# A change to a kernel

A Trainium2 kernel in Tile for eight cores. Each change is traced through the code before it is run; then its result is given, and at the end why.

## The inputs

From the reference program:

~~~python
kernel_name = 'mk_adaln_d1_jaxref_r4_d3448b'
~~~

The reference program's inputs, by name, type and shape, before any split over the cores:

~~~text
L0_attn_x: bfloat16 [2, 4096, 256]
L0_attn_f_in_proj: bfloat16 [1024, 256]
L0_attn_f_conv_w: bfloat16 [512, 1, 4]
L0_attn_f_conv_b: bfloat16 [512]
L0_attn_f_x_proj: bfloat16 [96, 512]
L0_attn_f_dt_w: bfloat16 [512, 64]
L0_attn_f_dt_b: bfloat16 [512]
L0_attn_f_A_log: bfloat16 [512, 16]
L0_attn_f_D: bfloat16 [512]
L0_attn_f_out_proj: bfloat16 [256, 512]
L0_attn_b_in_proj: bfloat16 [1024, 256]
L0_attn_b_conv_w: bfloat16 [512, 1, 4]
L0_attn_b_conv_b: bfloat16 [512]
L0_attn_b_x_proj: bfloat16 [96, 512]
L0_attn_b_dt_w: bfloat16 [512, 64]
L0_attn_b_dt_b: bfloat16 [512]
L0_attn_b_A_log: bfloat16 [512, 16]
L0_attn_b_D: bfloat16 [512]
L0_attn_b_out_proj: bfloat16 [256, 512]
L0_attn_ln_g: bfloat16 [256]
L0_attn_ln_b: bfloat16 [256]
L0_ffn_w1_w: bfloat16 [1024, 256]
L0_ffn_w1_s: bfloat16 [1024]
L0_ffn_w2_w: bfloat16 [1024, 256]
L0_ffn_w2_s: bfloat16 [1024]
L0_ffn_h1_w: bfloat16 [1024, 1024]
L0_ffn_h1_s: bfloat16 [1024]
L0_ffn_h2_w: bfloat16 [1024, 1024]
L0_ffn_h2_s: bfloat16 [1024]
L0_ffn_w3_w: bfloat16 [256, 1024]
L0_ffn_w3_s: bfloat16 [256]
L0_c: bfloat16 [2, 256]
L0_wmod: bfloat16 [256, 1536]
~~~

## The kernel

This version passes the check below.

~~~python
from concourse import mybir
import concourse.bass as bass
from concourse.kernels.custom_comms.mesh import tile_mesh_allgather_device, tile_mesh_alltoall_device
F = mybir.dt.float32
BF = mybir.dt.bfloat16
ACT = mybir.ActivationFunctionType
ALU = mybir.AluOpType
ALLC = ("core_a", "core_b", "hbm")
GROUPS = [list(range(8))]
EPS = 1e-5
NCH = 8
T = 512
def input_shard_spec():
    s = {
        "L0_attn_x": ("core_a", None, None),
        "L0_c": ("core_a", None),
        "L0_ffn_w3_w": (None, ALLC),
    }
    for n in ("w1", "w2", "h1", "h2"):
        s[f"L0_ffn_{n}_w"] = (ALLC, None)
        s[f"L0_ffn_{n}_s"] = (ALLC,)
    return s
def kernel(tc, ins, outs):
    nc = tc.nc
    V, S, G, SP = nc.vector, nc.scalar, nc.gpsimd, nc.sync
    class Counted:
        cols = 0.0
        def matmul(self, out, lhsT, rhs, **k):
            n = 1
            for d in rhs.shape[1:]:
                n *= d
            self.cols += n * rhs.shape[0] / 128
            return nc.tensor.matmul(out, lhsT, rhs, **k)
    PE = Counted()
    ins = {k: v[(slice(None),) * len(v.shape)] for k, v in ins.items()}
    out = outs[0]
    x_in = ins["L0_attn_x"][0].rearrange("(n p) m -> n p m", p=128)
    pid_sp = SP.partition_id()
    dir_sp = (pid_sp // 2) % 2
    half_sp = pid_sp % 2
    k_sp = pid_sp % 4
    pid_v = V.partition_id()
    dir_v = (pid_v // 2) % 2
    pid_a = S.partition_id()
    dir_a = (pid_a // 2) % 2
    base_a = (pid_a // 4) * 4
    from contextlib import ExitStack
    es = ExitStack()
    with es:
        pool = lambda name, bufs, **k: es.enter_context(tc.tile_pool(name=name, bufs=bufs, **k))
        cst = pool("cst", 1)
        dram = pool("dram", 1, space=bass.MemoryType.DRAM)
        dramr = pool("dramr", 2, space=bass.MemoryType.DRAM)
        w1 = pool("w1", 1)
        w2 = pool("w2", 2)
        w3 = pool("w3", 3)
        w4 = pool("w4", 4)
        wa = pool("wa", 4)
        psd = pool("psd", 2, space=bass.MemoryType.PSUM)
        psy = pool("psy", 1, space=bass.MemoryType.PSUM)
        psg = pool("psg", 3, space=bass.MemoryType.PSUM)
        def gbank(name="pg"):
            return psg.tile([128, 512], F, name=name, tag="pg")
        xin = {}
        def load_x(c):
            xt = w2.tile([128, 4, 256], BF, name="xt")
            for k in range(4):
                ti = 4 * c + k
                SP.dma_start(out=xt[:, k, :], in_=x_in[bass.ds(dir_sp * (31 - 2 * ti) + ti, 1)].rearrange("n p m -> (n p) m"))
            xin[c] = xt
        cT = cst.tile([128, 2], BF, name="cT")
        wmod = cst.tile([128, 2, 1536], BF, name="wmod")
        stg = cst.tile([128, 8, 22 * 128], BF, name="stg", tag="wall")
        sf = stg[:].rearrange("p a b -> p (a b)")
        s_ip = sf[:, 0:4096].rearrange("p (k m) -> p k m", m=256)
        s_op = sf[:, 4096:6144].rearrange("p (d h b c) -> p d h b c", d=2, h=2, b=2)
        s_xp = sf[:, 6144:7168].rearrange("p (k c) -> p k c", c=128)
        s_dw = sf[:, 7168:7680].rearrange("p (k r) -> p k r", r=64)
        s_al = sf[:, 7680:7808].rearrange("p (k r) -> p k r", r=16)
        s_cw = sf[:, 7808:7840].rearrange("p (k r) -> p k r", r=4)
        s_cb = sf[:, 7840:7848].rearrange("p (k r) -> p k r", r=1)
        s_db = sf[:, 7848:7856].rearrange("p (k r) -> p k r", r=1)
        s_D = sf[:, 7856:7864].rearrange("p (k r) -> p k r", r=1)
        W = lambda n, i: ins[f"L0_attn_{'fb'[i]}_{n}"]
        SP.dma_start(out=cT[:], in_=ins["L0_c"].rearrange("o (b p) -> p (o b)", p=128))
        for i in range(2):
            S.dma_start(out=s_ip[:, 8 * i:8 * i + 4, :], in_=W("in_proj", i)[0:512, :].rearrange("(h p) m -> p h m", p=128))
        wmod_in = ins["L0_wmod"].rearrange("(b p) e -> p b e", p=128)
        SP.dma_start(out=wmod[:, :, 0:512], in_=wmod_in[:, :, 0:512])
        for i in range(2):
            S.dma_start(out=s_cw[:, 4 * i:4 * i + 4, :], in_=W("conv_w", i).rearrange("(h p) o k -> p h (o k)", p=128))
        load_x(0)
        for i in range(2):
            S.dma_start(out=s_xp[0:96, 4 * i:4 * i + 4, :], in_=W("x_proj", i).rearrange("r (h c) -> r h c", c=128))
            SP.dma_start(out=s_ip[:, 8 * i + 4:8 * i + 8, :], in_=W("in_proj", i)[512:1024, :].rearrange("(h p) m -> p h m", p=128))
        for i in range(2):
            S.dma_start(out=s_cb[:, 4 * i:4 * i + 4, :], in_=W("conv_b", i).rearrange("(h p o) -> p h o", p=128, o=1))
            SP.dma_start(out=s_dw[:, 4 * i:4 * i + 4, :], in_=W("dt_w", i).rearrange("(h p) r -> p h r", p=128))
        for i in range(2):
            S.dma_start(out=s_db[:, 4 * i:4 * i + 4, :], in_=W("dt_b", i).rearrange("(h p o) -> p h o", p=128, o=1))
            SP.dma_start(out=s_al[:, 4 * i:4 * i + 4, :], in_=W("A_log", i).rearrange("(h p) r -> p h r", p=128))
            SP.dma_start(out=s_D[:, 4 * i:4 * i + 4, :], in_=W("D", i).rearrange("(h p o) -> p h o", p=128, o=1))
        load_x(1)
        SP.dma_start(out=wmod[:, :, 512:1536], in_=wmod_in[:, :, 512:1536])
        for i in range(2):
            for b in range(2):
                SP.dma_start(out=s_op[:, i, :, b, :], in_=W("out_proj", i)[128 * b:128 * b + 128, :].rearrange("p (h c) -> p h c", c=256))
        I = cst.tile([128, 128], BF, name="I")
        IJ = cst.tile([128, 2, 128], BF, name="IJ")
        P = cst.tile([128, 128], BF, name="P")
        mask = cst.tile([128, 32], BF, name="mask")
        G.memset(IJ[:], 1.0)
        G.affine_select(out=IJ[:, 0, :], in_=IJ[:, 0, :], compare_op=ALU.is_equal, fill=0.0, base=0, pattern=[[-1, 128]], channel_multiplier=1)
        G.affine_select(out=IJ[:, 1, :], in_=IJ[:, 1, :], compare_op=ALU.is_equal, fill=0.0, base=-127, pattern=[[1, 128]], channel_multiplier=1)
        V.tensor_copy(I[:], IJ[:, 0, :])
        V.tensor_copy(P[:], IJ[:, bass.ds(dir_v, 1), :].rearrange("p a b -> p (a b)"))
        J = IJ[:, 1, :]
        V.tensor_reduce(out=mask[:], in_=IJ[:, 0, :].rearrange("p (q j) -> p j q", q=4), op=ALU.max, axis=mybir.AxisListType.X)
        half_v = pid_v % 2
        ipx = w3.tile([128, 4, 256], BF, name="ipx", tag="h")
        ipz = w3.tile([128, 2, 256], BF, name="ipz", tag="hc")
        xp = w3.tile([96, 4, 128], BF, name="xp", tag="hc")
        dw = cst.tile([128, 2, 64], BF, name="dw")
        al = cst.tile([128, 2, 16], BF, name="al")
        opw = w3.tile([128, 512], BF, name="opw", tag="hc")
        o4 = dir_v * 4 + half_v * 2
        r4 = dir_v * 4 + 2 - half_v * 2
        o8 = dir_v * 8 + half_v * 2
        r8 = dir_v * 8 + 2 - half_v * 2
        own4 = bass.ds(o4, 2)
        oth4 = bass.ds(r4, 2)
        nh = cst.tile([128, 4], F, name="nh")
        G.memset(nh[:], -0.5)
        xns = {}
        def rstd(var_ap, n, eps, name):
            ve = w2.tile([128, 4], F, name="ve_" + name)
            V.tensor_scalar_add(ve[:, 0:n], var_ap, eps)
            rs = w2.tile([128, 4], F, name="rs_" + name)
            G.tensor_tensor(rs[:, 0:n], ve[:, 0:n], nh[:, 0:n], ALU.pow)
            return rs
        def norm(c):
            xt = xin.pop(c)
            st = w2.tile([128, 4, 6], F, name="st")
            mv = w2.tile([128, 4, 2], F, name="mv")
            for k in range(4):
                V.bn_stats(st[:, k, :], xt[:, k, :])
                if k == 1:
                    yield
            for k in range(4):
                V.bn_aggr(mv[:, k, :], st[:, k, :])
            rs = rstd(mv[:, :, 1], 4, EPS, "p")
            yield
            nm = w2.tile([128, 4], F, name="nm")
            if c >= 2:
                V.scalar_tensor_tensor(nm[:], mv[:, :, 0], -1.0, rs[:], ALU.mult, ALU.mult)
            xn = xns[c] = w1.tile([128, 4, 256], BF, name="xn")
            for k in range(4):
                if c < 2:
                    V.tensor_scalar(xn[:, k, :], xt[:, k, :], mv[:, k, 0:1], rs[:, k:k + 1], ALU.subtract, ALU.mult)
                else:
                    S.activation(xn[:, k, :], xt[:, k, :], ACT.Identity, bias=nm[:, k:k + 1], scale=rs[:, k:k + 1])
            if c + 2 < NCH:
                load_x(c + 2)
            yield
        for _ in norm(0):
            pass
        csf = cst.tile([128, 2], F, name="csf")
        S.activation(csf[:], cT[:], ACT.Silu)
        csp = cst.tile([128, 3, 2], BF, name="csp")
        r1 = cst.tile([128, 2], F, name="r1")
        r2 = cst.tile([128, 2], F, name="r2")
        V.tensor_copy(csp[:, 0], csf[:])
        V.tensor_sub(r1[:], csf[:], csp[:, 0])
        V.tensor_copy(csp[:, 1], r1[:])
        V.tensor_sub(r2[:], r1[:], csp[:, 1])
        V.tensor_copy(csp[:, 2], r2[:])
        modp = cst.tile([128, 4, 2], F, name="modp")
        def mods(i0):
            pm = gbank()
            for i in (i0, i0 + 1):
                v = (1, 0, 4, 3)[i]
                for mb in range(2):
                    n = 0
                    for part in range(3):
                        for kb in range(2):
                            PE.matmul(pm[:, i * 2 + mb:i * 2 + mb + 1], wmod[:, kb, v * 256 + mb * 128:v * 256 + mb * 128 + 128], csp[:, part, kb:kb + 1], start=(n == 0), stop=(n == 5))
                            n += 1
            V.tensor_copy(modp[:, i0:i0 + 2, :].rearrange("p a b -> p (a b)"), pm[:, 2 * i0:2 * i0 + 4])
            V.tensor_scalar_add(modp[:, i0:i0 + 1, :], modp[:, i0:i0 + 1, :], 1.0)
        mods(0)
        CA, SA, CB, SB = (lambda mb, i=i: modp[:, i, mb:mb + 1] for i in range(4))
        cwf = cst.tile([128, 16], F, name="cwf")
        cw3 = cwf[:].rearrange("p (k r) -> p k r", r=4)
        V.tensor_copy(cw3[:, 0:2], s_cw[:, own4, :])
        V.tensor_copy(cw3[:, 2:4], s_cw[:, oth4, :])
        V.tensor_copy(ipx[:, 0:2], s_ip[:, bass.ds(o8, 2), :])
        V.tensor_copy(ipx[:, 2:4], s_ip[:, bass.ds(r8, 2), :])
        dg = wa.tile([128, 16, 128], BF, name="dg", tag="a")
        for i in range(16):
            (V if i % 4 else G).tensor_scalar_mul(dg[:, i, :], I[:], cwf[:, i:i + 1])
        cbf = cst.tile([128, 4], F, name="cbf")
        V.tensor_copy(cbf[:, 0:2].unsqueeze(2), s_cb[:, own4, :])
        V.tensor_copy(cbf[:, 2:4].unsqueeze(2), s_cb[:, oth4, :])
        Wt = cst.tile([128, 4, 2, 512], BF, name="Wt")
        for tap in range(4):
            for mb in range(2):
                pw = gbank()
                for g in range(4):
                    PE.matmul(pw[:, g * 128:(g + 1) * 128], ipx[:, g, mb * 128:(mb + 1) * 128], dg[:, g * 4 + tap, :], start=True, stop=True)
                if mb == 0:
                    V.tensor_copy(Wt[:, tap, mb, :], pw[:])
                else:
                    S.copy(Wt[:, tap, mb, :], pw[:])
        dbDf = cst.tile([128, 2, 2], F, name="dbDf")
        Wz = cst.tile([128, 2, 256], BF, name="Wz")
        xpA = cst.tile([128, 4, 96], BF, name="xpA")
        dwT = cst.tile([64, 2, 128], BF, name="dwT")
        opT = cst.tile([128, 2, 256], BF, name="opT")
        Aneg = cst.tile([128, 32], F, name="Aneg")
        dD = cst.tile([128, 2, 128], BF, name="dD")
        def prep_rest():
            V.tensor_copy(xp[:, 0:2], s_xp[0:96, own4, :])
            V.tensor_copy(xp[:, 2:4], s_xp[0:96, oth4, :])
            V.tensor_copy(ipz[:], s_ip[:, bass.ds(o8 + 4, 2), :])
            V.tensor_copy(dw[:], s_dw[:, own4, :])
            V.tensor_copy(dbDf[:, 0, :].unsqueeze(2), s_db[:, own4, :])
            V.tensor_copy(dbDf[:, 1, :].unsqueeze(2), s_D[:, own4, :])
            V.tensor_copy(al[:], s_al[:, own4, :])
            V.tensor_copy(opw[:].unsqueeze(1), s_op.rearrange("p d h b c -> p (d h) (b c)")[:, bass.ds(dir_v * 2 + half_v, 1), :])
            pw = gbank()
            for mb in range(2):
                for g in range(2):
                    PE.matmul(pw[:, mb * 256 + g * 128:mb * 256 + (g + 1) * 128], ipz[:, g, mb * 128:(mb + 1) * 128], I[:], start=True, stop=True)
            V.tensor_copy(Wz[:].rearrange("p a b -> p (a b)"), pw[:])
            pw = gbank()
            pw4 = pw[:, 0:384].rearrange("p (g c) -> p g c", g=4)
            for g in range(4):
                PE.matmul(pw4[:, g, :], xp[:, g, :], I[0:96, 0:96], start=True, stop=True)
            V.tensor_copy(xpA[:], pw4)
            pw = gbank()
            for g in range(2):
                PE.matmul(pw[0:64, g * 128:(g + 1) * 128], dw[:, g, :], I[:], start=True, stop=True)
            V.tensor_copy(dwT[:].rearrange("p a b -> p (a b)"), pw[0:64, 0:256])
            pw = gbank()
            for g in range(2):
                for mb in range(2):
                    PE.matmul(pw[:, g * 256 + mb * 128:g * 256 + (mb + 1) * 128], opw[:, mb * 256 + g * 128:mb * 256 + (g + 1) * 128], I[:], start=True, stop=True)
            V.tensor_copy(opT[:].rearrange("p a b -> p (a b)"), pw[:])
            for g in range(2):
                V.tensor_scalar_mul(dD[:, g, :], I[:], dbDf[:, 1, g:g + 1])
        halo = cst.tile([128, 2, 3], BF, name="halo")
        G.memset(halo[:], 0.0)
        hl = cst.tile([128, 2, 16], F, name="hl")
        V.memset(hl[:], 0.0)
        send = cst.tile([128, 8, 256], BF, name="send")
        G.memset(send[:], 0.0)
        wown = cst.tile([128, 22 * 128], BF, name="wown", tag="ev")
        wall = cst.tile([128, 8, 22 * 128], BF, name="wall")
        modb = cst.tile([128, 4, 256], F, name="modb")
        def prep_ffn():
            wn = {}
            for n, cols in (("w1", 256), ("w2", 256), ("h1", 1024), ("h2", 1024)):
                t = (w2 if cols == 1024 else w1).tile([128, cols], BF, name=f"nat_{n}", tag={"w1": "xn2_0", "w2": "xn2_1"}.get(n, "hA"))
                SP.dma_start(out=t[:], in_=ins[f"L0_ffn_{n}_w"])
                s1 = cst.tile([128, 1], BF, name=f"s_{n}")
                SP.dma_start(out=s1[:], in_=ins[f"L0_ffn_{n}_s"].rearrange("(p o) -> p o", o=1))
                s1f = cst.tile([128, 1], F, name=f"sf_{n}")
                V.tensor_copy(s1f[:], s1[:])
                d = cst.tile([128, 128], BF, name=f"d_{n}")
                V.tensor_scalar_mul(d[:], I[:], s1f[:])
                wn[n] = (t, d)
            t3 = cst.tile([128, 2, 128], BF, name="nat_w3")
            SP.dma_start(out=t3[:], in_=ins["L0_ffn_w3_w"].rearrange("(b p) k -> p b k", p=128))
            s3 = cst.tile([128, 2], BF, name="s_w3")
            SP.dma_start(out=s3[:], in_=ins["L0_ffn_w3_s"].rearrange("(b p) -> p b", p=128))
            s3f = cst.tile([128, 2], F, name="sf_w3")
            V.tensor_copy(s3f[:], s3[:])
            d3 = cst.tile([128, 2, 128], BF, name="d_w3")
            for b in range(2):
                V.tensor_scalar_mul(d3[:, b, :], I[:], s3f[:, b:b + 1])
            blocks = []
            for n, nb in (("w1", 2), ("w2", 2), ("h1", 8), ("h2", 8)):
                t, d = wn[n]
                blocks += [(t[:, k * 128:(k + 1) * 128], d[:]) for k in range(nb)]
            blocks += [(t3[:, b, :], d3[:, b, :]) for b in range(2)]
            yield
            for i0 in range(0, 22, 4):
                bl = blocks[i0:i0 + 4]
                pw = gbank()
                for i, (l, r) in enumerate(bl):
                    PE.matmul(pw[:, i * 128:(i + 1) * 128], l, r, start=True, stop=True)
                yield
                S.copy(wown[:, i0 * 128:(i0 + len(bl)) * 128], pw[:, 0:len(bl) * 128])
            mods(2)
            yield
            tile_mesh_allgather_device(tc, wall[:], wown[:], "R P F -> S P R F", replica_groups=GROUPS, stream="w")
            yield
            csb = cst.tile([128, 3, 2, 128], BF, name="csb", tag="recv4")
            V.tensor_copy(csb[:], csp[:].unsqueeze(3).broadcast_to([128, 3, 2, 128]))
            lnt = w2.tile([128, 2, 256], BF, name="lnt", tag="th")
            for i, n in enumerate(("ln_g", "ln_b")):
                SP.dma_start(out=lnt[:, i, :], in_=ins[f"L0_attn_{n}"].rearrange("(o m) -> o m", o=1).broadcast_to([128, 256]))
            def bc(v):
                pw = gbank()
                n = 0
                for part in range(3):
                    for kb in range(2):
                        PE.matmul(pw[:, 0:256], csb[:, part, kb, :], wmod[:, kb, v * 256:(v + 1) * 256], start=(n == 0), stop=(n == 5))
                        n += 1
                return pw
            def gate(pw, dst):
                sg = w1.tile([128, 256], F, name="sg", tag="t2")
                ab = w2.tile([128, 256], F, name="ab", tag="x1_0")
                V.tensor_scalar(sg[:], pw[:, 0:256], 0.0, 2.0, ALU.is_ge, ALU.mult)
                V.tensor_scalar_add(sg[:], sg[:], -1.0)
                V.tensor_mul(ab[:], sg[:], pw[:, 0:256])
                V.scalar_tensor_tensor(dst, ab[:], 0.25, sg[:], ALU.max, ALU.mult)
            ga = w1.tile([128, 256], F, name="ga", tag="d2")
            pw = bc(2)
            yield
            gate(pw, ga[:])
            pw = bc(5)
            yield
            gate(pw, modb[:, 3, :])
            yield
            V.tensor_mul(modb[:, 0, :], ga[:], lnt[:, 0, :])
            pw = bc(1)
            yield
            V.scalar_tensor_tensor(modb[:, 1, :], pw[:, 0:256], 1.0, ga[:], ALU.add, ALU.mult)
            pw = bc(0)
            yield
            V.tensor_add(modb[:, 2, :], pw[:, 0:256], lnt[:, 1, :])
            V.tensor_mul(modb[:, 2, :], modb[:, 2, :], ga[:])
            yield
            for r in range(8):
                G.tensor_mul(wall[:, r, 20 * 128:22 * 128], wall[:, r, 20 * 128:22 * 128], modb[:, 3, :])
                yield
        ch = {}
        def prologue(c):
            d = ch[c] = {}
            xn = xns.pop(c)
            hT = w1.tile([128, 2, 3 + T], BF, name="hT")
            S.copy(hT[:, :, 0:3], halo[:])
            pts = []
            for mb in range(2):
                pt = gbank()
                pts.append(pt)
                for k in range(4):
                    PE.matmul(pt[:, k * 128:(k + 1) * 128], xn[:, k, mb * 128:(mb + 1) * 128], P[:], start=True, stop=True)
            yield
            for mb in range(2):
                S.activation(hT[:, mb, 3:], pts[mb][:], ACT.Identity, bias=SA(mb), scale=CA(mb))
            xz = w2.tile([128, 6, T], BF, name="xz")
            xi, zs = d["xi"], d["zs"] = xz[:, 0:4, :], xz[:, 4:6, :]
            for g in range(4):
                pt = gbank()
                for tap in range(4):
                    for mb in range(2):
                        PE.matmul(pt[:], Wt[:, tap, mb, g * 128:(g + 1) * 128], hT[:, mb, tap:tap + T], start=(tap == 0 and mb == 0), stop=(tap == 3 and mb == 1), skip_group_check=True)
                    if tap == 1:
                        yield
                if g == 0:
                    S.copy(halo[:], hT[:, :, T:T + 3])
                yield
                S.activation(xz[:, g, :], pt[:], ACT.Silu if c == 0 else ACT.Identity, bias=cbf[:, g:g + 1])
            pts = []
            for g in range(2):
                pt = gbank()
                pts.append(pt)
                for mb in range(2):
                    PE.matmul(pt[:], Wz[:, mb, g * 128:(g + 1) * 128], hT[:, mb, 3:3 + T], start=(mb == 0), stop=(mb == 1))
            yield
            if c == 0:
                for g in range(2):
                    S.activation(xz[:, 4 + g, :], pts[g][:], ACT.Silu)
            else:
                for g in range(2):
                    S.copy(xz[:, 4 + g, :], pts[g][:])
                xzf = xz[:].rearrange("p a b -> p (a b)")
                S.activation(xzf, xzf, ACT.Silu)
            yield
            pt = gbank()
            for g in range(4):
                PE.matmul(pt[0:96, :], xpA[:, g, :], xi[:, g, :], start=(g == 0), stop=(g == 3))
            yield
            dcs = w1.tile([96, T], BF, name="dcs")
            S.copy(dcs[:], pt[0:96, :])
            dc = d["dc"] = dramr.tile([16, T], BF, name="dcd")
            SP.dma_start(out=dc[:], in_=dcs[80:96, :])
            pts = []
            for g in range(2):
                pt = gbank()
                pts.append(pt)
                PE.matmul(pt[:], dwT[:, g, :], dcs[0:64, :], start=True, stop=True)
            yield
            dt = d["dt"] = w2.tile([128, 2, T], BF, name="dt")
            for g in range(2):
                S.activation(dt[:, g, :], pts[g][:], ACT.Softplus, bias=dbDf[:, 0, g:g + 1])
            pt2 = gbank()
            pb = pt2[:, 0:128].rearrange("p (b s) -> p b s", s=16)
            for b in range(8):
                for par in range(2):
                    PE.matmul(pb[64 * par:64 * par + 64, b, :], dcs[64:80, b::8], I[64:80, 64:80], start=True, stop=True)
            yield
            BT = w2.tile([128, 8, 8], BF, name="BT")
            pv = pt2[:, 0:128].rearrange("p (b pp r s) -> p b pp r s", b=8, pp=4, r=2)
            for par in range(2):
                (V.tensor_copy if c == 0 else S.copy)(BT[64 * par:64 * par + 64].rearrange("p b (pp s) -> p b pp s", pp=4), pv[64 * par:64 * par + 64, :, :, par, :])
            dgB = d["dgB"] = w2.tile([128, 8, 32, 8], BF, name="dgB")
            half_dgB = lambda E, b0: E.tensor_mul(dgB[:, b0:b0 + 4], mask[:].unsqueeze(1).unsqueeze(3).broadcast_to([128, 4, 32, 8]), BT[:, b0:b0 + 4].unsqueeze(2).broadcast_to([128, 4, 32, 8]))
            half_dgB(G, 0)
            u = w1.tile([128, 2, T], BF, name="u")
            for g in range(2):
                V.tensor_mul(u[:, g, :], dt[:, g, :], xi[:, g, :])
            uT = d["uT"] = w2.tile([128, 2, 8, 128], BF, name="uT")
            for g in range(2):
                pts = []
                for b0 in range(0, 8, 4):
                    pt = gbank()
                    pts.append(pt)
                    for b in range(4):
                        for par in range(2):
                            PE.matmul(pt[64 * par:64 * par + 64, b * 128:(b + 1) * 128], u[:, g, b0 + b::8], I[:], start=True, stop=True)
                if g == 0:
                    half_dgB(V if c == 0 else G, 4)
                yield
                for i, b0 in enumerate((0, 4)):
                    E = V.tensor_copy if c == 0 and g == 0 else S.copy
                    E(uT[:, g, b0:b0 + 4, :].rearrange("p a b -> p (a b)"), pts[i][:])
            yield
        recv = {}
        NP = 16 * NCH
        A_, PD_, H_, HC_, CQ_, YAC_ = {}, {}, {}, {}, {}, {}
        def idx(n):
            return n // 16, n % 8, (n // 8) % 2
        def e_cq(n):
            c, p, g = idx(n)
            t = CQ_[n] = w4.tile([128, 2, T], BF, name="Cq")
            SP.dma_start(out=t[:], in_=ch[c]["dc"][2 * p:2 * p + 2, :].unsqueeze(0).broadcast_to([128, 2, T]))
        def e_exp(n):
            c, p, g = idx(n)
            a = A_[n] = wa.tile([128, 2, T], F, name="a")
            for s in range(2):
                i = g * 16 + 2 * p + s
                S.activation(a[:, s, :], ch[c]["dt"][:, g, :], ACT.Exp, scale=Aneg[:, i:i + 1])
        def e_pd(n, warm=0):
            c, p, g = idx(n)
            par, pp = p % 2, p // 2
            uT, dgB = ch[c]["uT"], ch[c]["dgB"]
            pd = PD_[n] = psd.tile([128, T, 2], F, name="pd")
            for _ in range(warm):
                PE.matmul(pd[:, 0:256, :], I[:], Wt[:, 0, 0, :], start=True, stop=True, skip_group_check=True)
            for b in range(8):
                for q in range(2):
                    r = 64 * par + 32 * q
                    PE.matmul(pd[:, q * 256 + b:(q + 1) * 256:8, :], uT[r:r + 32, g, b, :], dgB[r:r + 32, b, :, 2 * pp:2 * pp + 2], start=True, stop=True, skip_group_check=True)
        def e_scan(n):
            c, p, g = idx(n)
            h = H_[n] = w3.tile([128, 2, T], BF, name="h")
            a, pd = A_.pop(n), PD_.pop(n)
            for s in range(2):
                V.tensor_tensor_scan(h[:, s, :], a[:, s, :], pd[:, :, s], hl[:, g, 2 * p + s:2 * p + s + 1], ALU.mult, ALU.add)
        def e_hc(n):
            c, p, g = idx(n)
            h = H_.pop(n)
            hc = HC_[n] = w3.tile([128, 2, T], BF, name="hc")
            G.tensor_mul(hc[:], h[:], CQ_.pop(n)[:])
            if c + 1 < NCH:
                G.tensor_copy(hl[:, g, 2 * p:2 * p + 2], h[:, :, T - 1])
        def e_yac(n):
            c, p, g = idx(n)
            if p == 0:
                YAC_[c, g] = psy.tile([128, T], F, name="yac")
                PE.matmul(YAC_[c, g][:], dD[:, g, :], ch[c]["xi"][:, g, :], start=True, stop=False, skip_group_check=True)
            hc = HC_.pop(n)
            for s in range(2):
                PE.matmul(YAC_[c, g][:], I[:], hc[:, s, :], start=False, stop=(p == 7 and s == 1), skip_group_check=True)
        def post(c):
            zs = ch[c]["zs"]
            yg = w1.tile([128, 2, T], BF, name="yg")
            for g in range(2):
                V.tensor_mul(yg[:, g, :], YAC_[c, g][:], zs[:, g, :])
                yield
            snd = send
            for k in range(0, 4, 2):
                po = gbank()
                for kk in range(2):
                    for g in range(2):
                        PE.matmul(po[:, kk * 256:(kk + 1) * 256], yg[:, g, (k + kk) * 128:(k + kk + 1) * 128], opT[:, g, :], start=(g == 0), stop=(g == 1))
                yield
                for kk in range(2):
                    slot = base_a + (k + kk) + dir_a * (3 - 2 * (k + kk))
                    S.copy(snd[:, bass.ds(slot, 1), :].rearrange("p a b -> p (a b)"), po[:, kk * 256:(kk + 1) * 256])
            yield
            rv = recv[c] = cst.tile([128, 8, 256], BF, name=f"recv{c}", tag=f"recv{c if c < 5 else 8 - c}")
            tile_mesh_alltoall_device(tc, rv[:], snd[:], replica_groups=GROUPS)
            yield
        def ffn(c):
            js = (c, NCH - 1 - c)
            last = c == NCH - 1
            x1s, xn2s, pfs, xos, ths = [], [], [], [], []
            for ji, j in enumerate(js):
                xo = w2.tile([128, 256], BF, name="xo")
                xos.append(xo)
                SP.dma_start(out=xo[:], in_=x_in[bass.ds(k_sp + 4 * j, 1)].rearrange("n p m -> (n p) m"))
            yield
            for ji, j in enumerate(js):
                pf = gbank()
                pfs.append(pf)
                rf, rb = recv[j], recv[NCH - 1 - j]
                for hh, (r_, M, sl) in enumerate(((rf, I[:], (0, 1, 4, 5)), (rb, J, (2, 3, 6, 7)))):
                    for n, s_ in enumerate(sl):
                        PE.matmul(pf[:, hh * 256:(hh + 1) * 256], M, r_[:, s_, :], start=(n == 0), stop=(n == 3))
            yield
            for ji in range(2):
                th = w2.tile([128, 512], BF, name="th")
                ths.append(th)
                S.activation(th[:], pfs[ji][:], ACT.Tanh, scale=0.5)
            yield
            def mixA(ji):
                xo, th = xos[ji], ths[ji]
                st = w2.tile([128, 2, 6], F, name="st2")
                mv = w2.tile([128, 2, 2], F, name="mv2")
                dd = w2.tile([128, 256], BF, name="dd")
                V.tensor_add(dd[:], th[:, 0:256], th[:, 256:512])
                V.bn_stats(st[:, 0, :], xo[:])
                V.bn_stats(st[:, 1, :], dd[:])
                for i in range(2):
                    V.bn_aggr(mv[:, i, :], st[:, i, :])
                ve = w2.tile([128, 2], F, name="ve2")
                V.tensor_scalar_add(ve[:, 0:1], mv[:, 0, 1:2], EPS)
                V.tensor_scalar_add(ve[:, 1:2], mv[:, 1, 1:2], 16 * EPS)
                rs = w2.tile([128, 2], F, name="rs2")
                G.tensor_tensor(rs[:], ve[:], nh[:, 0:2], ALU.pow)
                t3 = w2.tile([128, 256], BF, name="t3")
                G.tensor_add(t3[:], xo[:], modb[:, 2, :])
                mixd[ji] = (dd, mv, rs, t3)
            def mixB(ji):
                xo = xos[ji]
                dd, mv, rs, t3 = mixd[ji]
                t2 = w1.tile([128, 256], F, name="t2")
                V.scalar_tensor_tensor(t2[:], xo[:], mv[:, 0, 0:1], modb[:, 1, :], ALU.subtract, ALU.mult)
                V.scalar_tensor_tensor(t2[:], t2[:], rs[:, 0:1], t3[:], ALU.mult, ALU.add)
                d2 = w1.tile([128, 256], F, name="d2")
                V.scalar_tensor_tensor(d2[:], dd[:], mv[:, 1, 0:1], modb[:, 0, :], ALU.subtract, ALU.mult)
                x1 = w2.tile([128, 256], F, name="x1", tag=f"x1_{ji}")
                V.scalar_tensor_tensor(x1[:], d2[:], rs[:, 1:2], t2[:], ALU.mult, ALU.add)
                x1s.append(x1)
                st3 = w2.tile([128, 6], F, name="st3")
                mv3 = w2.tile([128, 2], F, name="mv3")
                V.bn_stats(st3[:], x1[:])
                V.bn_aggr(mv3[:], st3[:])
                mixd[ji] = (mv3, rstd(mv3[:, 1:2], 1, EPS, "f"))
            def mixC(ji):
                mv3, rs3 = mixd[ji]
                xn2 = w1.tile([128, 256], BF, name="xn2", tag=f"xn2_{ji}")
                V.tensor_scalar(xn2[:], x1s[ji][:], mv3[:, 0:1], rs3[:, 0:1], ALU.subtract, ALU.mult)
                xn2s.append(xn2)
            mixd = {}
            mixA(0)
            yield
            mixA(1)
            yield
            mixB(0)
            yield
            mixB(1)
            yield
            mixC(0)
            mixC(1)
            yield
            pt = gbank()
            for mb in range(2):
                for ji in range(2):
                    PE.matmul(pt[:, mb * 256 + ji * 128:mb * 256 + (ji + 1) * 128], xn2s[ji][:, mb * 128:(mb + 1) * 128], I[:], start=True, stop=True)
            yield
            h2 = w1.tile([128, 2, 256], BF, name="h2")
            for mb in range(2):
                V.tensor_scalar(h2[:, mb, :], pt[:, mb * 256:(mb + 1) * 256], CB(mb), SB(mb), ALU.mult, ALU.add)
            yield
            flat = lambda t, o: t[:, o:o + 2, :].rearrange("p a b -> p (a b)")
            hA = w2.tile([128, 8, 256], BF, name="hA", tag="hA")
            def l1(o, base):
                pt = gbank()
                for oo in range(2):
                    for k in range(2):
                        PE.matmul(pt[:, oo * 256:(oo + 1) * 256], wall[:, o + oo, (base + k) * 128:(base + k + 1) * 128], h2[:, k, :], start=(k == 0), stop=(k == 1))
                return pt
            if last:
                for o in range(0, 8, 2):
                    pa, pb = l1(o, 0), l1(o, 2)
                    S.activation(flat(hA, o), pa[:], ACT.Silu)
                    V.tensor_mul(flat(hA, o), flat(hA, o), pb[:])
            else:
                for o in range(0, 8, 4):
                    pts = [l1(o, 0), l1(o + 2, 0)]
                    yield
                    for i in range(2):
                        S.copy(flat(hA, o + 2 * i), pts[i][:])
                hAf = hA[:].rearrange("p a b -> p (a b)")
                S.activation(hAf, hAf, ACT.Silu)
                for o in range(0, 8, 4):
                    pts = [l1(o, 2), l1(o + 2, 2)]
                    yield
                    for i in range(2):
                        V.tensor_mul(flat(hA, o + 2 * i), flat(hA, o + 2 * i), pts[i][:])
                yield
            for base in (4, 12):
                hB = w2.tile([128, 8, 256], BF, name="hB", tag="hA")
                for o in range(0, 8, 2):
                    pt = gbank()
                    for oo in range(2):
                        for k in range(8):
                            PE.matmul(pt[:, oo * 256:(oo + 1) * 256], wall[:, o + oo, (base + k) * 128:(base + k + 1) * 128], hA[:, k, :], start=(k == 0), stop=(k == 7))
                    if last:
                        S.activation(flat(hB, o), pt[:], ACT.Gelu)
                    else:
                        yield
                        S.copy(flat(hB, o), pt[:])
                if not last:
                    hBf = hB[:].rearrange("p a b -> p (a b)")
                    S.activation(hBf, hBf, ACT.Gelu)
                    yield
                hA = hB
            y = w1.tile([128, 2, 256], BF, name="y")
            pt = gbank()
            for ji in range(2):
                for k in range(8):
                    PE.matmul(pt[:, ji * 256:(ji + 1) * 256], hA[:, k, ji * 128:(ji + 1) * 128], wall[:, k, 20 * 128:22 * 128], start=(k == 0), stop=(k == 7))
            yield
            for ji in range(2):
                V.tensor_add(y[:, ji, :], pt[:, ji * 256:(ji + 1) * 256], x1s[ji][:])
            yield
            ev = cst.tile([128, 8, 512], BF, name="ev", tag="ev")
            tile_mesh_allgather_device(tc, ev[:], y[:].rearrange("p a b -> p (a b)"), "R P F -> S P R F", replica_groups=GROUPS, stream="y")
            yield
            for b in range(2):
                for ji, j in enumerate(js):
                    SP.dma_start(out=out[b, 512 * j:512 * (j + 1), :].rearrange("(k p) m -> p k m", p=128), in_=ev[:, 4 * b:4 * b + 4, ji * 256:(ji + 1) * 256])
            yield
        def run(g):
            for _ in g:
                pass
        NORM = [-13, -11, -10]
        PRO = [-1, 0, 1, 2, 3, 4, 5, 6, 7, 8, 9, 10, 11, 12, 13, 14, 15]
        POST = [-6.5, 1.5, 2, 3, 4, 5]
        FFN = [1, 7, 8, 9, 10, 11, 12, 13, 14, 14.5, 15, 16, 17, 18, 19, 20, 20, 21, 22, 23, 24, 25, 26, 27, 30, 31, 31.5, 33, 39]
        FFN6 = [1, 7, 8, 9, 10, 11, 12, 13, 14, 14.5, 15, 16, 17, 18, 19, 19, 19, 20, 20, 21, 22, 22, 23, 23, 24, 25, 25.5, 26, 32]
        FFN7 = [1, 7, 7, 8, 9, 9, 10, 11, 11, 11.5, 12, 13, 14, 15, 16, 17, 18, 19, 20, 21, 22, 23, 24, 25, 26, 27, 27.5, 28, 35]
        PREP = [3, 5, 6, 8, 10, 13, 14, 15, 24, 26, 27, 28, 30, 31, 32, 35] + [64 + x for x in (1, 2, 3, 4, 5, 6, 7, 8, 9)]
        sched = {}
        def plan(g, base, slots):
            for x in slots:
                sched.setdefault(base + x, []).append(g)
        M = mybir.EngineType
        with tc.manual_schedule(engines={M.Activation, M.PE, M.DVE, M.Pool}):
            p0 = prologue(0)
            for _ in range(3):
                next(p0)
            prep_rest()
            run(norm(1))
            for _ in range(11):
                next(p0)
            S.activation(Aneg[:], al[:].rearrange("p a b -> p (a b)"), ACT.Exp)
            V.tensor_scalar_mul(Aneg[:], Aneg[:], -1.0)
            next(p0)
            next(p0)
            plan(p0, 1, [0])
            for c in range(NCH):
                base = 16 * c
                if c > 0:
                    plan(post(c - 1), base, POST)
                if c + 1 < NCH:
                    plan(prologue(c + 1), base, PRO if c else [0] + PRO[1:])
                if c + 2 < NCH:
                    plan(norm(c + 2), base + 16, NORM)
                if c >= 5:
                    plan(ffn(c - 1), base, FFN if c < 6 else FFN6 if c < 7 else FFN7)
            plan(prep_ffn(), 0, PREP)
            fin = post(NCH - 1)
            plan(fin, NP, POST[:1])
            for n in range(3):
                e_cq(n)
            e_exp(0)
            e_exp(1)
            e_exp(2)
            e_pd(0)
            for i in range(NP):
                for g_ in sched.pop(i - 0.5, []):
                    next(g_, None)
                warm = max(0, min(2, round((2150 - PE.cols) / 512))) if i else 0
                if i + 1 < NP:
                    e_pd(i + 1, warm)
                PE.cols = 0.0
                if i >= 2:
                    e_yac(i - 2)
                e_scan(i)
                e_hc(i)
                if i + 3 < NP:
                    e_cq(i + 3)
                for g_ in sched.pop(i, []):
                    next(g_, None)
                if i + 3 < NP:
                    e_exp(i + 3)
            e_yac(NP - 2)
            e_yac(NP - 1)
            rest = [g_ for k in sorted(sched) for g_ in sched[k]]
            fs = [g_ for g_ in rest if g_ is not fin]
            run(fin)
            for g_ in fs:
                next(g_, None)
            run(ffn(NCH - 1))
~~~

## The check

Each version is built for the chip and then run in the instruction-level simulator with its race detector on. The run must end, and the outputs must be finite and agree with the reference within bounds. A version can fail by a data race, a semaphore race, a deadlock, NaN or inf, wrong values, a read of memory that it has not written, or a refusal by the build. The simulator fills memory that was never written with NaN and refuses most reads of bytes that still belong to an earlier tile. Tile gives a tile its slot at its first write; tiles of one tag take their slots in the order in which the code first writes them, while other ready work may be reordered; a deadlock over slots is found when the kernel is built.

## Change 1, to the kernel above

~~~diff
--- before.py
+++ after.py
@@ -259,29 +259,30 @@
         modb = cst.tile([128, 4, 256], F, name="modb")
         def prep_ffn():
             wn = {}
+            dall = w1.tile([128, 4, 128], BF, name="dall", tag="t2")
             for n, cols in (("w1", 256), ("w2", 256), ("h1", 1024), ("h2", 1024)):
-                t = (w2 if cols == 1024 else w1).tile([128, cols], BF, name=f"nat_{n}", tag={"w1": "xn2_0", "w2": "xn2_1"}.get(n, "hA"))
+                t = (w3 if cols == 1024 else w1).tile([128, cols], BF, name=f"nat_{n}", tag={"w1": "xn2_0", "w2": "xn2_1"}.get(n, "hA"))
                 SP.dma_start(out=t[:], in_=ins[f"L0_ffn_{n}_w"])
                 s1 = cst.tile([128, 1], BF, name=f"s_{n}")
                 SP.dma_start(out=s1[:], in_=ins[f"L0_ffn_{n}_s"].rearrange("(p o) -> p o", o=1))
                 s1f = cst.tile([128, 1], F, name=f"sf_{n}")
                 V.tensor_copy(s1f[:], s1[:])
-                d = cst.tile([128, 128], BF, name=f"d_{n}")
-                V.tensor_scalar_mul(d[:], I[:], s1f[:])
+                d = dall[:, len(wn), :]
+                V.tensor_scalar_mul(d, I[:], s1f[:])
                 wn[n] = (t, d)
-            t3 = cst.tile([128, 2, 128], BF, name="nat_w3")
+            t3 = w2.tile([128, 2, 128], BF, name="nat_w3", tag="dd")
             SP.dma_start(out=t3[:], in_=ins["L0_ffn_w3_w"].rearrange("(b p) k -> p b k", p=128))
             s3 = cst.tile([128, 2], BF, name="s_w3")
             SP.dma_start(out=s3[:], in_=ins["L0_ffn_w3_s"].rearrange("(b p) -> p b", p=128))
             s3f = cst.tile([128, 2], F, name="sf_w3")
             V.tensor_copy(s3f[:], s3[:])
-            d3 = cst.tile([128, 2, 128], BF, name="d_w3")
+            d3 = w1.tile([128, 2, 128], BF, name="d_w3", tag="d2")
             for b in range(2):
                 V.tensor_scalar_mul(d3[:, b, :], I[:], s3f[:, b:b + 1])
             blocks = []
             for n, nb in (("w1", 2), ("w2", 2), ("h1", 8), ("h2", 8)):
                 t, d = wn[n]
-                blocks += [(t[:, k * 128:(k + 1) * 128], d[:]) for k in range(nb)]
+                blocks += [(t[:, k * 128:(k + 1) * 128], d) for k in range(nb)]
             blocks += [(t3[:, b, :], d3[:, b, :]) for b in range(2)]
             yield
             for i0 in range(0, 22, 4):
@@ -339,7 +340,7 @@
         def prologue(c):
             d = ch[c] = {}
             xn = xns.pop(c)
-            hT = w1.tile([128, 2, 3 + T], BF, name="hT")
+            hT = w1.tile([128, 2, 3 + T], BF, name="hT", tag="hT")
             S.copy(hT[:, :, 0:3], halo[:])
             pts = []
             for mb in range(2):
@@ -409,7 +410,7 @@
             dgB = d["dgB"] = w2.tile([128, 8, 32, 8], BF, name="dgB")
             half_dgB = lambda E, b0: E.tensor_mul(dgB[:, b0:b0 + 4], mask[:].unsqueeze(1).unsqueeze(3).broadcast_to([128, 4, 32, 8]), BT[:, b0:b0 + 4].unsqueeze(2).broadcast_to([128, 4, 32, 8]))
             half_dgB(G, 0)
-            u = w1.tile([128, 2, T], BF, name="u")
+            u = w1.tile([128, 2, T], BF, name="u", tag="hT")
             for g in range(2):
                 V.tensor_mul(u[:, g, :], dt[:, g, :], xi[:, g, :])
             uT = d["uT"] = w2.tile([128, 2, 8, 128], BF, name="uT")
@@ -511,12 +512,14 @@
                 for hh, (r_, M, sl) in enumerate(((rf, I[:], (0, 1, 4, 5)), (rb, J, (2, 3, 6, 7)))):
                     for n, s_ in enumerate(sl):
                         PE.matmul(pf[:, hh * 256:(hh + 1) * 256], M, r_[:, s_, :], start=(n == 0), stop=(n == 3))
-            yield
+                if ji == 0:
+                    yield
             for ji in range(2):
                 th = w2.tile([128, 512], BF, name="th")
                 ths.append(th)
                 S.activation(th[:], pfs[ji][:], ACT.Tanh, scale=0.5)
-            yield
+                if ji == 0:
+                    yield
             def mixA(ji):
                 xo, th = xos[ji], ths[ji]
                 st = w2.tile([128, 2, 6], F, name="st2")
@@ -567,7 +570,6 @@
             yield
             mixC(0)
             mixC(1)
-            yield
             pt = gbank()
             for mb in range(2):
                 for ji in range(2):
@@ -578,7 +580,7 @@
                 V.tensor_scalar(h2[:, mb, :], pt[:, mb * 256:(mb + 1) * 256], CB(mb), SB(mb), ALU.mult, ALU.add)
             yield
             flat = lambda t, o: t[:, o:o + 2, :].rearrange("p a b -> p (a b)")
-            hA = w2.tile([128, 8, 256], BF, name="hA", tag="hA")
+            hA = w3.tile([128, 8, 256], BF, name="hA", tag="hA")
             def l1(o, base):
                 pt = gbank()
                 for oo in range(2):
@@ -605,12 +607,14 @@
                         V.tensor_mul(flat(hA, o + 2 * i), flat(hA, o + 2 * i), pts[i][:])
                 yield
             for base in (4, 12):
-                hB = w2.tile([128, 8, 256], BF, name="hB", tag="hA")
+                hB = w3.tile([128, 8, 256], BF, name="hB", tag="hA")
                 for o in range(0, 8, 2):
                     pt = gbank()
                     for oo in range(2):
+                        if oo and not last:
+                            yield
                         for k in range(8):
-                            PE.matmul(pt[:, oo * 256:(oo + 1) * 256], wall[:, o + oo, (base + k) * 128:(base + k + 1) * 128], hA[:, k, :], start=(k == 0), stop=(k == 7))
+                            PE.matmul(pt[:, oo * 256:(oo + 1) * 256], wall[:, o + oo, (base + k) * 128:(base + k + 1) * 128], hA[:, k, :], start=(k == 0), stop=(k == 7), skip_group_check=True)
                     if last:
                         S.activation(flat(hB, o), pt[:], ACT.Gelu)
                     else:
@@ -624,8 +628,10 @@
             y = w1.tile([128, 2, 256], BF, name="y")
             pt = gbank()
             for ji in range(2):
+                if ji and not last:
+                    yield
                 for k in range(8):
-                    PE.matmul(pt[:, ji * 256:(ji + 1) * 256], hA[:, k, ji * 128:(ji + 1) * 128], wall[:, k, 20 * 128:22 * 128], start=(k == 0), stop=(k == 7))
+                    PE.matmul(pt[:, ji * 256:(ji + 1) * 256], hA[:, k, ji * 128:(ji + 1) * 128], wall[:, k, 20 * 128:22 * 128], start=(k == 0), stop=(k == 7), skip_group_check=True)
             yield
             for ji in range(2):
                 V.tensor_add(y[:, ji, :], pt[:, ji * 256:(ji + 1) * 256], x1s[ji][:])
@@ -640,12 +646,12 @@
         def run(g):
             for _ in g:
                 pass
-        NORM = [-13, -11, -10]
+        NORM = [-7, -5, -3]
         PRO = [-1, 0, 1, 2, 3, 4, 5, 6, 7, 8, 9, 10, 11, 12, 13, 14, 15]
         POST = [-6.5, 1.5, 2, 3, 4, 5]
-        FFN = [1, 7, 8, 9, 10, 11, 12, 13, 14, 14.5, 15, 16, 17, 18, 19, 20, 20, 21, 22, 23, 24, 25, 26, 27, 30, 31, 31.5, 33, 39]
-        FFN6 = [1, 7, 8, 9, 10, 11, 12, 13, 14, 14.5, 15, 16, 17, 18, 19, 19, 19, 20, 20, 21, 22, 22, 23, 23, 24, 25, 25.5, 26, 32]
-        FFN7 = [1, 7, 7, 8, 9, 9, 10, 11, 11, 11.5, 12, 13, 14, 15, 16, 17, 18, 19, 20, 21, 22, 23, 24, 25, 26, 27, 27.5, 28, 35]
+        FFN = [1, 7, 8, 9, 10, 11, 12, 13, 13.5, 14, 15, 16, 18, 19, 20, 21, 22, 23, 24, 25, 26, 27, 28, 30, 31, 32, 33, 33, 34, 35, 35, 36, 38, 39, 39.5, 41, 47]
+        FFN6 = [1, 7, 8, 9, 10, 11, 12, 13, 13.5, 14, 15, 16, 18, 19, 20, 20, 21, 21, 22, 23, 23, 24, 25, 27, 27, 28, 28, 29, 29, 30, 30, 31, 32, 32, 32, 32, 40]
+        FFN7 = [1, 7, 8, 9, 10, 11, 12, 13, 13.5] + [16] * 30
         PREP = [3, 5, 6, 8, 10, 13, 14, 15, 24, 26, 27, 28, 30, 31, 32, 35] + [64 + x for x in (1, 2, 3, 4, 5, 6, 7, 8, 9)]
         sched = {}
         def plan(g, base, slots):
~~~

### Trace

1. The hunks, in order.
- prep_ffn: the four `d_*` tiles become slices of `dall` (w1, tag "t2"); `nat_h1`/`nat_h2` go to w3 tag "hA"; `nat_w3` to w2 "dd"; `d_w3` to w1 "d2".
- prologue: `u` shares w1 tag "hT" with `hT`.
- ffn: yields inside the pf and th loops replace the yields after them; the yield after mixC goes.
- ffn: hA/hB move to w3 (three slots); yields split each hB bank and the y bank in two, with `skip_group_check=True`.
- Slots: NORM, FFN, FFN6 and FFN7 are rewritten.

2. Space per partition. "hA" grows from 2×4096 to 3×4096, +4096. Removed: four `d_*` 4×256=1024, `nat_w3` 512, `d_w3` 512, `u` 2048; total 4096. `dall` is 4×128×2=1024, equal to t2's 256×4. `d_w3` (512) fits d2's 1024, and `nat_w3` (512) equals dd. `u` (2048) fits hT's 2060. Net zero.

3. Are `dall` and `d3` still read when their tag is reused? Their reads are the block matmuls, i0=0..20. `sg` (t2) and `ga` (d2) are written after the weight allgather in the same generator. `d = dall[:, len(wn), :]` has indices 0..3, since `wn[n] = (t, d)` follows; the four slices are disjoint. Closed.

4. Can `u` and `hT` block each other in one slot? Prologue has 17 segments. hT is last read by the Wz matmuls in segment 10; `u` is written in segment 15 and last read in segment 16. The next `hT` is written in the next prologue's segment 1, at slot 16c+15, where the older prologue's segment 17 is listed first. Prologue 0 has run 16 segments before prologue 1 begins. Order hT, u, hT holds.

5. NORM: norm(c+2) has three segments, at 16c+9, 16c+11 and 16c+13; prologue(c+2) pops `xns` at 16c+15. The single `xn` slot was last read at 16c−1 (slot 0 for c=0). Closed.

6. Segments of a non-last ffn: xo 1; pf0 2; pf1+th0 3; th1+mixA0 4; mixA1 5; mixB 6, 7; mixC+pt 8; h2 9; l1 10–13; muls 14; base 4: 15–23; base 12: 24–32; y matmuls 33, 34; add 35; allgather 36; output 37. FFN and FFN6 each have 37 entries; FFN7 has 9+30=39, and `next(g_, None)` absorbs two. Every segment runs.

7. The recv tags. recv[5] takes recv3's slot at 101; ffn(4) reads recv[3] at 87/88. ffn(5) reads recv[5] at 103. recv[6] is emitted at 117, after ffn(5) read recv[2] at 103/104; ffn(6) reads it at 119. recv[7] comes after 128; ffn(6) read recv[1] by 120. Closed.

8. "hA" lifetimes over three slots. ffn(4): hA 95–107, hB 102–115, second hB 112–119. ffn(5): hA 111–120, hB 117–126, second hB 124–128. At 112 the live tiles are ffn(4) hB, ffn(5) hA and the new one: three. At 117: hA5, hB2_4 and the new one: three. At 124: hB1_5 and the new one. ffn(6) first writes its hA after ffn(5)'s y matmuls. Never a fourth.

9. x1_0/x1_1 have two slots. ffn(4)'s pair ends with the add at 119.5; ffn(6)'s are written at 123/124; ffn(5)'s live past 128. Two at most. h2: ffn(4) 93.5–98, ffn(5) 109.5–114, ffn(6) from 125.5. Closed.

10. Can a half-written psg bank deadlock the three banks? The dangerous state is a PE first write needing a bank whose reader waits on later PE work.
- Slot 98: ffn(4) leaves two l1 banks; post's `po` takes the conv bank, whose ScalarE reader waits on nothing later. The next conv bank waits for the muls or the `po` copy at 99. scan(99) precedes those muls on VectorE, and its pd was emitted at the start of trip 98. Open path.
- Slot 104: C half-written, Wz0, pf0. Wz1 takes pf0's bank after th0, which follows only older ScalarE work. pf1 takes a Wz bank after the copies at 105; those need only earlier matmuls. C's second half comes later, but none of those copies needs it.
- Slot 110: E half-written plus two uT banks; the l1 banks wait for the uT copies at 111, which depend on earlier matmuls.
- Slots 114/115: `po` and H wait for G's copy and the muls, again on older work.
- Slot 119: Y, D and pf0 fill three banks; Y's reader is at 119.5.
No cycle.

11. Does splitting a bank damage sums? The oo=1 group's first matmul clears the bank's written-bits, not its data, as the Trainium skill's PSUM page states. The oo=0 group has already finished all eight k steps and adds no more. The copy follows both halves. Likewise for y, where ji=0 finishes before ji=1 starts. Closed.

12. The `ev` slot, cst with one buffer, also shared with `wown`. ffn(4): allgather at 121, output at 127. ffn(5): slots 96+32=128 four times (segments 33–36), output at 136. ffn(6): 112+16=128 thirty times. `rest` sorts the keys, so after `run(fin)` the order is ffn(5) 33–36, all of ffn(6) 10–37, then ffn(5) 37. Hence ffn(6)'s `ev` is first written in code before the DMAs that read ffn(5)'s `ev`. Is that a cycle?

13. ffn(6)'s `ev` must wait for the release of ffn(5)'s, which waits for four output DMAs on SP. Those depend only on allgather 5. They stand after ffn(6)'s output DMAs in code, but `manual_schedule(engines={M.Activation, M.PE, M.DVE, M.Pool})` leaves SP out, so ready SP work may go ahead. The `out` ranges are disjoint: j in (5,2) against (6,1). No printed edge makes output 5 wait for ffn(6). The interior of `tile_mesh_allgather_device` is not printed, so whether it pins SP order is left open; the printed lines form no cycle.

14. Slot release also protects the data: the ev(6) write follows the release, which depends on all readers of ev(5). Neither stale data nor a race follows from the printed lines.

15. Weighing: space, counts, lifetimes and banks close. The riskiest access is the first write of ffn(6)'s `ev` ahead of ffn(5)'s output reads; it closes on SP being absent from the manual engine set. If that fails, a build-time deadlock would be the result. The forecast is a pass, with that reservation.

Verdict before the run: it passes the check (chance of passing: 66 in 100).

### Result

The version passed the check.

## Why change 1 passed

A near version deadlocked:

~~~text
concourse.bass_interp.DeadlockException: Deadlock detected!
Tile y_6909 (needed by I-6927, InstTensorTensor from kernel.py::638) is waiting for a slot of tag 'y' (without tag= or offset=, a tile's tag is its name) of pool 'w1' (bufs=1); all of that tag's slots are held by y_6688.
If the tiles on a line above must be live at the same time, raise bufs= for their tag or give some of them another tag.
Core 0, ins I-6928, InstTensorTensor from kernel.py::638 deadlocked waiting for instruction I-6927, InstTensorTensor from kernel.py::638 to start in instruction I-6928
[cut]
~~~

From that version to this one:

~~~diff
--- before.py
+++ after.py
@@ -571,5 +571,4 @@
             mixC(0)
             mixC(1)
-            yield
             pt = gbank()
             for mb in range(2):
~~~

Most easily broken is the tail. `rest` drains key 128 in planning order: ffn(5)'s four `32` entries, then ffn(6)'s `[16] * 30`; ffn(5)'s last entry, key 136, follows. A non-last ffn now has 37 segments: y add 35, allgather 36, output 37. So ffn(5)'s four calls run segments 33 to 36. The allgather that reads its `y` is issued before ffn(6) writes the next `y` into the one slot of w1. Only the output DMAs are left for 136, on SP, which `manual_schedule` does not list.

The near version has one more line, the `yield` after `mixC(1)`: 38 segments. The same four calls stop at the add, segment 36. The rest of ffn(6) follows, including its y add and allgather; ffn(5)'s allgather comes only at 136. The message shows this: `y_6909` waits for the slot held by `y_6688`, at the `V.tensor_add(y...)` line. Likely ffn(5)'s allgather stands behind ffn(6)'s on a queue held to code order; the body of `tile_mesh_allgather_device` is not printed. The rule, from the message and the code: the last reader of a `bufs=1` slot must not stand, on a queue held to code order, behind work that needs the next write; issuing it before the next writer makes sure of that.

There ffn(4) and ffn(5) would also lose their outputs, each having 37 entries for 38 segments (not run).

On a chip. No chip run of this version is shown, and a pass in the simulator leaves that open.

The trace in hindsight. The forecast was right. Steps 6 and 12 decided it: 37 segments against 37, 37 and 39 entries, and segments 33 to 36 of ffn(5) ahead of ffn(6) at key 128. The recount agrees. The gap: the one `y` slot, which the near version shows to be the tight one, was not examined; steps 12 to 15 followed `ev` instead. Segment 36 being ffn(5)'s allgather closes it. Step 13 rested on the unprinted allgather body. The pass settles its doubt for the simulator: ffn(5)'s output DMAs, written after ffn(6)'s allgather, do not deadlock.

To carry over. When yields or slot lists of interleaved generators change, recount segments against entries, and for each one-buffer tag check that the older generator's last reader is issued before the newer generator's first write, or is free to run ahead of it as the output DMAs that read `ev` are here, above all where leftover entries are drained in a burst.
